# A change to a kernel

A Trainium2 kernel in raw Bass. Each change is traced through the code before it is run; then its result is given, and at the end why.

## The inputs

From the reference program:

~~~python
kernel_name = 'mk_gnn_ffn_d1_gnn_r32_d356f4'
~~~

The reference program's inputs, by name, type and shape:

~~~text
x: float32 [10000, 512]
src: int32 [10000]
dst: int32 [10000]
L0_gnn_W_self: float32 [3, 512, 512]
L0_gnn_W_neigh: float32 [3, 512, 512]
L0_gnn_b: float32 [3, 512]
L0_ffn_Wg: float32 [512, 8]
L0_ffn_W1: float32 [8, 512, 64]
L0_ffn_b1: float32 [8, 64]
L0_ffn_W2: float32 [8, 64, 512]
L0_ffn_b2: float32 [8, 512]
L0_ffn_ln_g: float32 [512]
L0_ffn_ln_b: float32 [512]
L0_ffn_out_g: float32 [512]
L0_ffn_out_b: float32 [512]
~~~

## The kernel

This version passes the check below. Parts that the changes do not touch are left out, as marked.

~~~python
from contextlib import ExitStack
import concourse.bass as bass
from concourse import mybir
ALU = mybir.AluOpType
ACT = mybir.ActivationFunctionType
AX = mybir.AxisListType
F32 = mybir.dt.float32
F16 = mybir.dt.float16
I32 = mybir.dt.int32
U32 = mybir.dt.uint32
P = 128
N = 10000
E = 10000
D = 512
KC = D // P
LAYERS = 3
EXPERTS = 8
HIDDEN = 64
EPT = P - 1
T = -(-E // EPT)
TN = -(-N // P)
# ... lines 22 to 28 stand in the diff
CARRY = 2.0 ** 14
WUP = 2.0 ** 12
LN_UP = 2.0 ** 10
H_UP = 2.0 ** 14
FF_UP = 2.0 ** 13
Y_LN, Y_H = 2.0 ** 8, 2.0 ** 13
ROOT_D = 22.63
class Tile:
    def __init__(self, U, j, k, run=0):
        self.U, self.j, self.k, self.run = U, j, k, run
# ... lines 39 to 46 left out
    def slot(self, ring):
        return self.k % ring
    def landed(self, ring):
        before = self.run * ((T + ring - 1 - self.k % ring) // ring)
        return 16 * (self.j * (self.U // ring) + self.k // ring + 1 + before)
def run_steps(eng, U, tiles, stages, begin, end, run=0):
    offs = [o for o, _ in stages]
    first = U if min(offs) >= 0 else U * (-(-(2 - min(offs)) // U))
    last = first + (tiles - 1 - max(max(offs), 0) - first) // U * U
    lo, hi = max(first, -(-begin // U) * U), min(last, end // U * U)
    def step(j, k, peeled):
        for off, f in stages:
            if not peeled or 0 <= k + off < tiles:
                f(Tile(U, j, k + off, run))
    if hi - lo < 2 * U:
        lo = hi = end
    for t in range(begin, lo):
        step(0, t, True)
    if lo < hi:
        with eng.Fori(lo // U, hi // U) as j:
            for k in range(U):
                step(j, k, False)
    for t in range(hi, end):
        step(0, t, True)
# ... lines 71 to 76 stand in the diff
def hold(eng, done, *waits):
    for _, n in waits:
        if not isinstance(n, int):
            eng.lower_val(n)
    eng.wait_ge(done, 1)
    for sem, n in waits:
        if not (isinstance(n, int) and n <= 0):
            eng.wait_ge(sem, n)
# ... lines 85 to 88 left out
        self.s2 = [sem(f"p0_s2{i}") for i in range(2)]
# ... lines 90 to 99 left out
        self.yhi = sem("p0_yhi")
        self.ylo = sem("p0_ylo")
        self.sp = sem("p0_own")
        self.sev = sem("p0_self")
# ... lines 104 to 110 left out
        self.s2 = [sem(f"s2{i}") for i in range(2)]
# ... lines 112 to 115 left out
        self.smat = sem("smat")
# ... lines 117 to 130 left out
        self.yhi = sem("yhi")
        self.ylo = sem("ylo")
        self.sp = sem("own")
        self.sev = sem("self")
# ... lines 135 to 181 left out
def build(nc, x, src, dst, W_self, W_neigh, b, Wg, W1, b1, W2, b2, ln_g, ln_b, out_g, out_b, out):
    with ExitStack() as ctx:
# ... lines 184 to 187 left out
        def sem(name):
            return ctx.enter_context(nc.semaphore(name))
# ... lines 190 to 194 left out
        info = dram("node_info", [N, 2], F32)
        table = dram("slot_table", [SLOTS, 2], F32)
        NAMES = ["n0", "s0", "n1", "s1", "n2", "s2", "w1", "w2"]
        WT = {n: sb(f"w_{n}", [P, 2, KC, D], F16) for n in NAMES}
        wg16 = sb("wg16", [P, KC, 2 * EXPERTS], F16)
        b2s = sb("b2s", [3 * EXPERTS, D], F16)
        raw = sb("raw", [P, 2, KC, D])
        sq = sb("sq", [P, KC, D])
        ups = sb("ups", [P, 16])
        downs = sb("downs", [P, 16])
        nrm = sb("nrm", [P, 16])
        cmax = sb("cmax", [P, 16])
        bias = sb("bias", [P, LAYERS, D])
        b1b = sb("b1b", [P, D])
        ogb = sb("ogb", [P, D])
        obb = sb("obb", [P, D])
        wgr = sb("wgr", [P, KC, EXPERTS])
        wgs = sb("wgs", [P, KC, EXPERTS])
        bgb = sb("bgb", [P, EXPERTS])
        b2r = sb("b2r", [3 * EXPERTS, D])
        b2h = sq[0:3 * EXPERTS, 3, 0:D // 2].bitcast(F16)
        sqb2 = sb("sqb2", [EXPERTS, D])
        rowmask = sb("rowmask", [3 * EXPERTS, 1])
        gcol = sb("gcol", [P, KC])
        bcol = sb("bcol", [P, KC])
        bmat = sb("bmat", [P, KC, P])
        small = sb("small", [P, 16])
        ones = sb("ones", [P, P])
        iden = sb("iden", [P, P])
        iden16 = sb("iden16", [P, P], F16)
        upper = sb("upper", [P, P])
        iota_i = sb("iota_i", [P, 3 * P], I32)
        iota_row = sb("iota_row", [P, P])
        iota127 = sb("iota127", [P, P])
        edge_no = sb("edge_no", [P, EPT])
        node_no_i = sb("node_no_i", [NP_, NF], I32)
        node_no = sb("node_no", [NP_, NF])
        tile128 = sb("tile128", [P, 1])
        rowval = sb("rowval", [P, 1])
        halfpow = sb("halfpow", [P, 2])
        mhalf2 = sb("mhalf2", [P, 2])
        expo = sb("expo", [P, 1], U32)
# ... lines 237 to 247 left out
        X = [sb(f"X{i}", [P, D]) for i in range(2)]
# ... lines 249 to 251 left out
        HH = [sb(f"HH{i}", [P, 2, D], F16) for i in range(2)]
        HT = [sb(f"HT{i}", [P, 2, KC, P], F16) for i in range(2)]
# ... lines 254 to 266 left out
        c2row = sb("c2row", [2, P], F16)
        b1s = sb("b1s", [2, D], F16)
        b1h = sq[0:2, 3, 0:D // 2].bitcast(F16)
        psA = [ps(f"psA{i}", [P, D]) for i in range(2)]
        psT = [ps(f"psT{i}", [P, 2, KC, P], F16) for i in range(2)]
        psY = [ps(f"psY{i}", [P, D]) for i in range(2)]
        psS = [ps(f"psS{i}", [P, D]) for i in range(2)]
        s_const = sem("s_const")
# ... lines 275 to 283 stand in the diff
        s_scale = sem("s_scale")
        s_whi = sem("s_whi")
        s_wlo = sem("s_wlo")
        s_bload = sem("s_bload")
        s_dv = sem("s_dv")
        s_pl = sem("s_pl")
        s_bm = sem("s_bm")
        s_ffb = sem("s_ffb")
        s_wgain = sem("s_wgain")
        s_epad = sem("s_epad")
        s_eload = sem("s_eload")
        s_tab = sem("s_tab")
        s_tabp = sem("s_tabp")
        s_infoz = sem("s_infoz")
        s_sc = [sem(f"s_scat{i}") for i in range(2)]
        s_nload = sem("s_nload")
        s_tload = sem("s_tload")
        s_tinit = sem("s_tinit")
        s_scat_in = sem("s_scat_in")
        s_scat_cp = sem("s_scat_cp")
        s_tables = sem("s_tables")
        def view(at, parts, n, dt=F32):
# ... lines 306 to 312 left out
        dstT = view(P * 18, P, 80, U32)
        infoT = view(P * 19, P, 160).rearrange("p (t two) -> p t two", two=2)
# ... lines 315 to 318 left out
        stot = view(P * 27, T, 1)
        smat = view(P * 28, T, NP_)
        iu = view(P * 29, T, 2 * T)
        NB = 0
        nI = view(NB, NP_, 2 * NF).rearrange("p (k two) -> p k two", two=2)
        nZ, nCZ, nR, nSL, nDG = (view(NB + P * (2 + i), NP_, NF) for i in range(5))
        Fj = view(NB + P * 7, NP_, T)
        S1 = view(NB + P * 8, NP_, T)
        slotT = view(P * 9, P, 80, U32)
        ndT = view(P * 10, P, 160).rearrange("p (t two) -> p t two", two=2)
        tI = view(P * 12, T, 2 * P).rearrange("p (k two) -> p k two", two=2)
        tA = view(P * 14, T, P)
        tB = view(P * 15, T, P)
# ... lines 332 to 335 left out
        C = {n: i for i, n in enumerate(NAMES)}
        CG, CB = 8, 9
        FINAL = 10
        NPREP = 10
        ctx.enter_context(nc.allow_non_contiguous_dma(reason="the layernorm's gain and bias, as columns"))
        block = ctx.enter_context(nc.Block())
        EX_ = EXPERTS
# ... lines 343 to 354 left out
        FH = [rawf[:, D * (2 + i):D * (3 + i)].bitcast(F16).rearrange("p (a n) -> p a n", a=2) for i in range(2)]
# ... lines 356 to 373 left out
        def products(eng, acc, lhs, w, stop=True):
            n = 0
            for c in range(KC):
                for a, bpart in ((0, 0), (0, 1), (1, 0)):
                    mm = eng.matmul(acc, lhs[:, a, c, :], w[:, bpart, c, :], start=(n == 0),
# ... lines 379 to 382 left out
        def _(sp):
# ... lines 384 to 390 left out
            sp.dma_start(info.rearrange("(p k) two -> p (k two)", p=NP_), zero).then_inc(s_tinit, 16)
            sp.dma_start(table.rearrange("(p k) two -> p k two", p=T), tinit).then_inc(s_tinit, 16)
            sp.dma_start(bcol[:, :], ln_b.rearrange("(c p) -> p c", p=P)).then_inc(s_bload, 16)
            sp.dma_start(gcol[:, :], ln_g.rearrange("(c p) -> p c", p=P)).then_inc(s_bload, 16)
            for l in range(LAYERS):
                sp.dma_start(bias[:, l, :], b[l, :].partition_broadcast(P)).then_inc(s_bload, 16)
            sp.dma_start(b1b[:, :], b1.rearrange("e h -> (e h)").partition_broadcast(P)).then_inc(s_bload, 16)
            sp.dma_start(ogb[:, :], out_g.partition_broadcast(P)).then_inc(s_bload, 16)
            sp.dma_start(obb[:, :], out_b.partition_broadcast(P)).then_inc(s_bload, 16)
# ... lines 400 to 406 stand in the diff
                to = raw[:, m % 2, :, :]
                if name == "w1":
                    for c in range(KC):
                        sp.dma_start(to[:, c, :].rearrange("p (e h) -> p e h", e=EX_),
                                     W1[:, c * P:(c + 1) * P, :].rearrange("e p h -> p e h")).then_inc(s_wload[m % 2], 16)
                elif name == "w2":
                    w2f = W2.rearrange("e h d -> (e h) d")
                    for c in range(KC):
                        sp.dma_start(to[:, c, :], w2f[c * P:(c + 1) * P, :]).then_inc(s_wload[m % 2], 16)
                else:
# ... lines 417 to 422 stand in the diff
                rows = P if not (isinstance(t.t, int) and t.t == TN - 1) else NLAST
                sp.dma_start(X[t.slot(2)][0:rows, :], x[bass.ds(t.t * P, rows), :]).then_inc(s.x[t.slot(2)], 16)
            def store(t):
                rows = P if not (isinstance(t.t, int) and t.t == TN - 1) else NLAST
                sp.wait_ge(s.yhi, (t + 1).n)
                sp.wait_ge(s.ylo, (t + 1).n)
# ... lines 429 to 435 stand in the diff
                if l == 2:
                    for i in range(2):
                        sp.wait_ge(q.s2[i], 16 * ((T + 1 - i) // 2))
                def load_self(t, s=s, l=l):
                    after(sp, s.r, (t + -1).n)
                    sp.dma_start(Sl[t.slot(2)][:, :], Sd[l - 1][bass.ds(t.t * P, P), :]).then_inc(s.xs[t.slot(2)], 16)
                def store_self(t, s=s, l=l):
                    sp.wait_ge(s.sev, (t + 1).n)
# ... lines 444 to 456 left out
        def _(pool):
            node_limit = pool.alloc_register("node_limit")
            slot_limit = pool.alloc_register("slot_limit")
# ... lines 460 to 462 left out
            def link(ins):
                n[0] += 1
                ins.then_inc(s_pl, 1)
                pool.wait_ge(s_pl, n[0])
# ... lines 467 to 483 left out
            link(pool.memset(rowmask[:, :], 1.0))
            pool.memset(rowmask[0:1, :], 1.0).then_inc(s_const, 1)
            def columns(index, value, to, limit, rows, i, at, count, copied):
                pool.tensor_copy(cpI[i][0:rows, 0:count], index[0:rows, bass.ds(at, count)]).then_inc(s_scat_cp, 1)
                pool.tensor_copy(cpV[i][0:rows, 0:count, :], value[0:rows, bass.ds(at, count), :]
                                 ).then_inc(s_scat_cp, 1)
                hold(pool, s_const, (s_scat_cp, copied))
                for k in range(count):
# ... lines 492 to 528 stand in the diff
                U = 4
                last = ph[l - 1]
                tiles = TN if l == 1 else T
                for i in range(2):
                    pool.wait_ge(last.ys[i], (2 if l == 3 else 1) * 16 * ((tiles + 1 - i) // 2))
                    if l == 1:
                        pool.wait_ge(last.s2[i], 16 * ((tiles + 1 - i) // 2))
# ... lines 536 to 581 left out
            def own(t):
                return Tile(t.U, t.j, t.k)
# ... lines 584 to 610 left out
            def put_out(t):
# ... lines 612 to 617 left out
                pool.indirect_dma_start(out[:, :], bass.IndirectOffsetOnAxis(ap=idx[2][i][:, 0:1], axis=0),
                                        OUT[i], None, bounds_check=node_limit, oob_is_err=False
                                        ).then_inc(f3.out[i], 16)
            run_tiles(pool, 8, T, [(3, rs_of), (4, norm), (-4, zr_of), (-1, hs_of), (-5, put_out), (7, gather),
                                   (5, by_node), (1, xob)], 2)
            for i in range(2):
# ... lines 624 to 631 stand in the diff
                after(act, s_cn, m)
# ... lines 633 to 645 stand in the diff
                act.wait_ge(s.rr, (t + 1).n)
                after(act, s.tr, (t + -1).n)
                act.activation(HH[i][:, 0, :], R[i][:, :], ACT.Copy, scale=LN_UP).then_inc(s.hhi, 1)
            def yhi(t, l):
                i = t.slot(2)
                s = ph[l]
                act.wait_ge(s.y, (t + 1).n)
                if not (isinstance(t.t, int) and t.t < 2):
# ... lines 654 to 660 stand in the diff
                if isinstance(t.t, int) and t.t == T - 1:
                    return
                act.wait_ge(s.agg, (t + 1).n)
                o = nxt.slot(GRING)
                act.wait_ge(s.g[o], nxt.landed(GRING))
                act.activation(G[o][0:1, 0:D], psA[0 if l == 3 else i][0:1, :], ACT.Copy, scale=1.0 / CARRY
# ... lines 667 to 691 left out
            def own(t):
                return Tile(t.U, t.j, t.k)
# ... lines 694 to 740 left out
        def _(dve):
            n = [0]
            def link(ins):
                n[0] += 1
                ins.then_inc(s_dv, 1)
                dve.wait_ge(s_dv, n[0])
# ... lines 747 to 761 left out
            def scales(c, k):
                dve.wait_ge(s_nrm, k)
                if c == C["w1"]:
                    link(dve.tensor_reduce(small[:, 2:3], b1b[:, :], AX.X, ALU.max, apply_absolute_value=True))
                    link(dve.tensor_scalar(nrm[:, c:c + 1], small[:, 2:3], 1.0 / 32, nrm[:, c:c + 1], ALU.mult, ALU.max))
                bits = nrm[:, c:c + 1].bitcast(U32)
                link(dve.tensor_scalar(expo[:, :], bits, 0x7F800000, None, ALU.bitwise_and))
                link(dve.tensor_scalar(downs[:, c:c + 1], expo[:, :].bitcast(F32), 0.5 / WUP, None, ALU.mult))
                link(dve.tensor_scalar(ups[:, c:c + 1].bitcast(U32), expo[:, :], 0x7F800000, None, ALU.bitwise_xor))
                return dve.tensor_scalar(ups[:, c:c + 1], ups[:, c:c + 1], WUP, None, ALU.mult)
# ... lines 772 to 804 left out
            link(dve.memset(infoT[:, 79:80, :], 0.0))
            link(dve.tensor_copy(colT[:, :], psA[1][:, 0:T]))
            link(dve.tensor_copy(infoT[:, 0:T, 0], psA[1][:, T:2 * T]))
            link(dve.tensor_copy(infoT[:, 0:T, 1], psA[1][:, 2 * T:3 * T]))
            link(dve.tensor_copy(dstT[:, 0:T], psA[1][:, 3 * T:4 * T]))
            dve.tensor_copy(srcT[:, :], psA[1][:, 4 * T:5 * T]).then_inc(s_scat_in, 1)
            dve.wait_ge(s_bload, 16 * 12)
# ... lines 812 to 890 stand in the diff
                dve.wait_ge(s.x[i], t.landed(2))
                after(dve, s.rr, (t + -1).n)
                dve.bn_stats(st6[:, :], X[i][:, :]).then_inc(s.r, 1)
                hold(dve, s_const, (s.r, (t + 1).n))
# ... lines 895 to 897 left out
                dve.tensor_scalar(ssm[:, i:i + 1], mv[:, i, 1:2], LN_EPS, None, ALU.add).then_inc(s.ss, 1)
            def norm0(t):
# ... lines 900 to 909 left out
            def turn(t, l):
                s = ph[l]
                i = t.slot(2)
                dve.wait_ge(s.tr, (t + 1).n)
                after(dve, s.sp, (t + -1).n)
                dve.tensor_copy(HT[i][:, :, :, :], psT[i][:, :, :, :]).then_inc(s.ht, 1)
            def ylo(t, l):
                s = ph[l]
                i = t.slot(2)
                dve.wait_ge(s.yhi, (t + 1).n)
                k = Y_LN / (WUP * LN_UP) if l == 0 else Y_H / (WUP * H_UP)
                dve.scalar_tensor_tensor(YB[i][:, D:2 * D], psY[i][:, :], k, YB[i][:, 0:D], ALU.mult, ALU.subtract
                                         ).then_inc(s.ylo, 1)
            def sev(t, l):
                s = ph[l]
                i = t.slot(2)
                dve.wait_ge(s.sp, (t + 1).n)
                if not (isinstance(t.t, int) and t.t < 2):
                    dve.wait_ge(s.s2[i], (t + -2).landed(2))
# ... lines 929 to 934 stand in the diff
                    dve.scalar_tensor_tensor(junk[0:NP_, c * T:(c + 1) * T], Fj, nR[:, at], S1, ALU.is_le, ALU.mult,
                                             accum_out=nSL[:, at]).then_inc(s_free, 1)
            def slots_by_node():
                dve.wait_ge(s_free, NF)
                link(dve.tensor_tensor(nSL, nSL, nR, ALU.add))
                link(dve.tensor_tensor(nSL, nSL, nZ, ALU.mult))
                link(dve.tensor_tensor(nSL, nSL, nI[:, :, 0], ALU.add))
                dve.tensor_scalar(nDG, nI[:, :, 1], 1.0, None, ALU.max).then_inc(s_tab, 1)
            def slots_turned():
                dve.wait_ge(s_tabp, 5)
                link(dve.tensor_copy(slotT[0:NF, :], psA[1][0:NF, 0:NP_]))
                link(dve.tensor_copy(ndT[0:NF, :, 0], psA[1][0:NF, NP_:2 * NP_]))
                dve.tensor_copy(ndT[0:NF, :, 1], psA[1][0:NF, 2 * NP_:3 * NP_]).then_inc(s_scat_in, 1)
            def slot_table_loaded():
                dve.wait_ge(s_tload, 16)
                link(dve.tensor_copy(tA, tI[:, :, 0]))
                dve.tensor_copy(tB, tI[:, :, 1]).then_inc(s_tab, 1)
            def tables():
                dve.wait_ge(s_tabp, 6)
                link(dve.tensor_copy(permf, psA[1][:, 0:T]))
                link(dve.tensor_copy(degf, psA[1][:, T:2 * T]))
                link(dve.tensor_copy(poutT[:, :], permf))
                link(dve.scalar_tensor_tensor(pinT[:, :], permf, float(N), permf, ALU.is_lt, ALU.mult))
                link(dve.reciprocal(invdeg[:, :], degf))
                for l in range(LAYERS):
                    c = C[f"n{l}"]
# ... lines 961 to 978 stand in the diff
                after(dve, s.agg, (t + (1 - GRING)).n)
                dve.tensor_scalar(Sm[i][:, :], iota_row[:, :], colT[:, bass.ds(t.t, 1)], rowval[:, 0:1],
                                  ALU.is_equal, ALU.mult).then_inc(s.smat, 1)
            def carry_lo(t, l):
                s = ph[l]
                i, o = t.slot(2), (t + 1).slot(GRING)
                if isinstance(t.t, int) and t.t == T - 1:
# ... lines 986 to 1025 left out
            def own(t):
                return Tile(t.U, t.j, t.k)
# ... lines 1028 to 1194 left out
        def _(pe):
            pe.wait_ge(s_const, 1)
            pe.wait_ge(s_constv, 1)
            def tp(o, i, rows):
                return pe.transpose(o, i, iden[0:rows, 0:rows])
            pe.wait_ge(s_tab, 1)
            tp(psA[1][0:1, 0:T], pm_col[:, 0:1], T).then_inc(s_tabp, 1)
            pe.wait_ge(s_tab, 2)
            tp(psA[1][0:T, 0:1], pm_row[0:1, 0:T], 1).then_inc(s_tabp, 1)
            pe.wait_ge(s_tab, 3)
            for k, a in enumerate((eCOL, eSLOT, eDEG, eDST, eSRC)):
# ... lines 1206 to 1221 stand in the diff
                    mm = pe.matmul(psA[0][:, :], ones[:, :], sq[:, c, :], start=(c == 0),
                                   stop=(c == KC - 1 and name != "w2"))
                if name == "w2":
# ... lines 1225 to 1240 stand in the diff
                pe.wait_ge(s.hhi, (t + 1).n)
                pe.wait_ge(s.hlo, (t + 1).n)
                after(pe, s.ht, (t + -1).n)
                for a in range(2):
                    for c in range(KC):
                        mm = pe.transpose(psT[i][:, a, c, :], HH[i][:, a, c * P:(c + 1) * P], iden16[:, :])
                mm.then_inc(s.tr, 1)
            def neigh(t, l):
                s = ph[l]
                i = t.slot(2)
                pe.wait_ge(s.ht, (t + 1).n)
                after(pe, s.ylo, (t + -1).n)
                products(pe, psY[i][:, :], HT[i], WT[f"n{l}"]).then_inc(s.y, 1)
            def own(t, l):
                s = ph[l]
# ... lines 1256 to 1272 stand in the diff
                g = t.slot(GRING)
                pe.wait_ge(s.g[g], t.landed(GRING))
                pe.wait_ge(s.smat, (t + 1).n)
                if isinstance(t.t, int) and t.t == 0:
# ... lines 1277 to 1287 left out
            def own(t):
                return Tile(t.U, t.j, t.k)
            def up(t):
# ... lines 1291 to 1297 left out
                mm = products(pe, psG[:, 0:EX_], HT[i], wg16.rearrange("p c (a e) -> p a c e", a=2))
                mm.then_inc(f3.pre, 1)
            def turn_h(t):
# ... lines 1301 to 1308 left out
                for a in range(2):
                    for c in range(KC):
                        mm = pe.transpose(psH[:, a, c, :], FH[i][:, a, c * P:(c + 1) * P], iden16[:, :])
                mm.then_inc(f3.th2, 1)
            def turn_x(t):
# ... lines 1314 to 1318 left out
                for a in range(2):
                    for c in range(KC):
                        mm = pe.transpose(psX[:, a, c, :], HH[i][:, a, c * P:(c + 1) * P], iden16[:, :])
# ... lines 1322 to 1351 left out
~~~

## The check

Each version is built for the chip and then run in the instruction-level simulator with its race detector on. The run must end, and the outputs must be finite and agree with the reference within bounds. A version can fail by a data race, a semaphore race, a deadlock, NaN or inf, wrong values, a read of memory that it has not written, or a refusal by the build. The simulator fills memory that was never written with NaN and refuses most reads of bytes that still belong to an earlier tile.

## Change 1, to the kernel above

~~~diff
--- before.py
+++ after.py
@@ -22,7 +22,14 @@
 NLAST = N - (TN - 1) * P
 NP_, NF = 80, N // 80
 SLOTS = T * P
-STEP_SLOTS, STEP_SCATTER, STEP_TABLES = 4, 34, 58
+N_FIRST = 2
+STEP_GATE = 26
+STEP_INFO = 12
+STEP_SLOTS = 16
+STEP_SCATTER = 44
+STEP_TABLES = 67
+def WSTEP(m):
+    return 2 + 4 * (m - N_FIRST)
 GRING = 4
 BIG = float(1 << 20)
 LN_EPS = 1e-5
@@ -71,6 +78,15 @@
 def run_tiles(eng, U, tiles, stages, run=0):
     offs = [o for o, _ in stages]
     run_steps(eng, U, tiles, stages, -max(max(offs), 0), tiles - min(min(offs), 0), run)
+def run_plan(eng, U, tiles, stages, jobs, windows=()):
+    offs = [o for o, _ in stages]
+    begin, end = -max(max(offs), 0), tiles - min(min(offs), 0)
+    cuts = sorted({begin, end} | {j[0] for j in jobs} | {e for w in windows for e in w[:2]})
+    for a, b in zip(cuts, cuts[1:]):
+        for at, f, arg in jobs:
+            if at == a:
+                f() if arg is None else f(arg)
+        run_steps(eng, U, tiles, stages + [(0, f) for x, y, f in windows if x <= a and b <= y], a, b)
 def after(eng, sem, n):
     if not (isinstance(n, int) and n <= 0):
         eng.wait_ge(sem, n)
@@ -275,9 +291,9 @@
         s_constv = sem("s_constv")
         s_wload = [sem(f"s_wload{i}") for i in range(2)]
         s_free = sem("s_free")
+        s_ranks = sem("s_ranks")
         s_sq = sem("s_sq")
         s_sqb = sem("s_sqb")
-        s_b1done = sem("s_b1done")
         s_cn = sem("s_cn")
         s_cmax = sem("s_cmax")
         s_nrm = sem("s_nrm")
@@ -400,7 +416,8 @@
             sp.dma_start(wgr[:, :, :], Wg.rearrange("(c p) e -> p c e", p=P)).then_inc(s_bload, 16)
             for i in range(3):
                 sp.dma_start(b2r[EX_ * i:EX_ * (i + 1), :], b2[:, :]).then_inc(s_bload, 16)
-            for m, name in enumerate(NAMES):
+            def load_weight(m):
+                name = NAMES[m]
                 if m >= 2:
                     sp.wait_ge(s_wlo, m - 1)
                     sp.wait_ge(s_whi, m - 1)
@@ -417,6 +434,8 @@
                     w, l = M_OF[name]
                     for c in range(KC):
                         sp.dma_start(to[:, c, :], w[l, c * P:(c + 1) * P, :]).then_inc(s_wload[m % 2], 16)
+            load_weight(0)
+            load_weight(1)
             s = ph[0]
             def load_x(t):
                 after(sp, s.rr, (t + -1).n)
@@ -429,7 +448,9 @@
                 sp.dma_start(Yd[0][bass.ds(t.t * P, rows), :], YB[t.slot(2)][0:rows, :]).then_inc(s.ys[t.slot(2)], 16)
                 sp.wait_ge(s.sev, (t + 1).n)
                 sp.dma_start(Sd0[bass.ds(t.t * P, rows), :], SB[t.slot(2)][0:rows, :]).then_inc(s.s2[t.slot(2)], 16)
-            run_tiles(sp, 2, TN, [(4, load_x), (0, store)])
+            run_plan(sp, 2, TN, [(4, load_x), (0, store)],
+                     [(-2, load_weight, 2), (-2, load_weight, 3)]
+                     + [(WSTEP(m - 1) + 1, load_weight, m) for m in range(4, len(NAMES))])
             for l in (1, 2):
                 s = ph[l]
                 q = ph[l - 1]
@@ -492,37 +513,47 @@
                     pool.indirect_dma_start(
                         to[:, :], bass.IndirectOffsetOnAxis(ap=cpI[i][0:rows, k:k + 1], axis=0),
                         cpV[i][0:rows, k, :], None, bounds_check=limit, oob_is_err=False).then_inc(s_sc[i], 16)
+            def largest_norm(m):
+                pool.wait_ge(s_cmax, m + 1)
+                pool.tensor_tensor(nrm[:, m:m + 1], cmax[:, m:m + 1], halfpow[:, 0:1], ALU.pow).then_inc(s_nrm, 1)
             pool.wait_ge(s_tinit, 32)
             pool.wait_ge(s_scat_in, 1)
-            for g in range(10):
+            for g in range(4):
                 if g >= 2:
                     pool.wait_ge(s_sc[g % 2], 128 * (g // 2))
                 columns(dstT, infoT, info, node_limit, P, g % 2, 8 * g, 8, 2 * (g + 1))
-                if g < NPREP - 1:
-                    pool.wait_ge(s_cmax, g + 1)
-                    pool.tensor_tensor(nrm[:, g:g + 1], cmax[:, g:g + 1], halfpow[:, 0:1], ALU.pow).then_inc(s_nrm, 1)
-            for i in range(2):
-                pool.wait_ge(s_sc[i], 640)
-            pool.dma_start(nI, info.rearrange("(p k) two -> p k two", p=NP_)).then_inc(s_nload, 16)
+                if g < N_FIRST:
+                    largest_norm(g)
             s = ph[0]
             def dev0(t):
                 pool.wait_ge(s.ss, (t + 1).n)
                 after(pool, s.rr, (t + -1).n)
                 pool.tensor_tensor(scl[:, t.slot(2):t.slot(2) + 1], ssm[:, t.slot(2):t.slot(2) + 1],
                                    halfpow[:, 1:2], ALU.pow).then_inc(s.sc, 1)
+            def info_columns(t):
+                i = t.slot(2)
+                pool.wait_ge(s_sc[i], (t + -2).landed(2) * 4 + 256)
+                columns(dstT, infoT, info, node_limit, P, i, t.t * 4 + 32, 4, t.t * 2 + 10)
+            def info_done():
+                for i in range(2):
+                    pool.wait_ge(s_sc[i], 640)
+                pool.dma_start(nI, info.rearrange("(p k) two -> p k two", p=NP_)).then_inc(s_nload, 16)
             def slot_columns(t):
                 g = t + -STEP_SCATTER
                 i = t.slot(2)
-                pool.wait_ge(s_sc[i], 640 if isinstance(g.t, int) and g.t < 2 else (g + -2).landed(2) * 4 + 640)
-                columns(slotT, ndT, table, slot_limit, NF, i, g.t * 4, 4, g.t * 2 + 22)
-            run_steps(pool, 2, TN, [(3, dev0)], -3, STEP_SCATTER)
-            pool.wait_ge(s_scat_in, 2)
-            run_steps(pool, 2, TN, [(3, dev0), (0, slot_columns)], STEP_SCATTER, STEP_SCATTER + 2)
-            run_steps(pool, 2, TN, [(3, dev0), (0, slot_columns)], STEP_SCATTER + 2, STEP_SCATTER + 20)
-            for i in range(2):
-                pool.wait_ge(s_sc[i], 1280)
-            pool.dma_start(tI, table.rearrange("(p k) two -> p k two", p=T)).then_inc(s_tload, 16)
-            run_steps(pool, 2, TN, [(3, dev0)], STEP_SCATTER + 20, TN)
+                pool.wait_ge(s_sc[i], (g + -2).landed(2) * 4 + 640)
+                columns(slotT, ndT, table, slot_limit, NF, i, g.t * 4, 4, g.t * 2 + 34)
+            def slot_columns_in():
+                pool.wait_ge(s_scat_in, 2)
+            def slot_columns_done():
+                for i in range(2):
+                    pool.wait_ge(s_sc[i], 1280)
+                pool.dma_start(tI, table.rearrange("(p k) two -> p k two", p=T)).then_inc(s_tload, 16)
+            run_plan(pool, 2, TN, [(3, dev0)],
+                     [(WSTEP(m) + 2, largest_norm, m) for m in range(N_FIRST, len(NAMES))]
+                     + [(STEP_GATE + 2, largest_norm, CG), (STEP_INFO, info_done, None),
+                        (STEP_SCATTER, slot_columns_in, None), (STEP_SCATTER + 20, slot_columns_done, None)],
+                     [(0, STEP_INFO, info_columns), (STEP_SCATTER, STEP_SCATTER + 20, slot_columns)])
             pool.wait_ge(s_tables, 1)
             for l in (1, 2, 3):
                 s = ph[l]
@@ -624,8 +655,9 @@
                 pool.wait_ge(f3.out[i], 16 * ((T + 1 - i) // 2))
         @block.scalar
         def _(act):
-            act.wait_ge(s_bload, 0 + 16 * 12)
-            for m, name in enumerate(NAMES):
+            act.wait_ge(s_bload, 16 * 12)
+            def squares(m):
+                name = NAMES[m]
                 act.wait_ge(s_wload[m % 2], 64 * (m // 2 + 1))
                 if name == "w1":
                     act.wait_ge(s_wgain, 1)
@@ -633,13 +665,18 @@
                 act.activation(sq[:, :, :], raw[:, m % 2, :, :], ACT.Square).then_inc(s_sq, 1)
                 if name == "w2":
                     act.activation(sqb2[:, :], b2r[0:EX_, :], ACT.Square).then_inc(s_sqb, 1)
+            def weight_hi(m):
                 act.wait_ge(s_scale, m + 1)
-                act.activation(WT[name][:, 0, :, :], raw[:, m % 2, :, :], ACT.Copy, scale=ups[:, m:m + 1]
+                act.activation(WT[NAMES[m]][:, 0, :, :], raw[:, m % 2, :, :], ACT.Copy, scale=ups[:, m:m + 1]
                                ).then_inc(s_whi, 1)
-            act.wait_ge(s_wgain, 2)
-            act.wait_ge(s_cn, 8)
-            act.activation(sq[:, 0, 0:KC * EX_].rearrange("p (c e) -> p c e", c=KC), wgs[:, :, :], ACT.Square
-                           ).then_inc(s_sq, 1)
+            def gate_squares():
+                act.wait_ge(s_wgain, 2)
+                act.wait_ge(s_cn, 8)
+                act.activation(sq[:, 0, 0:KC * EX_].rearrange("p (c e) -> p c e", c=KC), wgs[:, :, :], ACT.Square
+                               ).then_inc(s_sq, 1)
+            for m in range(N_FIRST):
+                squares(m)
+                weight_hi(m)
             s = ph[0]
             def hi0(t):
                 i = t.slot(2)
@@ -654,7 +691,10 @@
                     act.wait_ge(s.ys[i], (t + -2).landed(2))
                 k = Y_LN / (WUP * LN_UP) if l == 0 else Y_H / (WUP * H_UP)
                 act.activation(YB[i][:, 0:D], psY[i][:, :], ACT.Copy, scale=k).then_inc(s.yhi, 1)
-            run_tiles(act, 2, TN, [(2, hi0), (0, lambda t: yhi(t, 0))])
+            rest = range(N_FIRST, len(NAMES))
+            run_plan(act, 2, TN, [(2, hi0), (0, lambda t: yhi(t, 0))],
+                     [(WSTEP(m), squares, m) for m in rest] + [(WSTEP(m) + 3, weight_hi, m) for m in rest]
+                     + [(STEP_GATE, gate_squares, None)])
             def carry_hi(t, l):
                 s = ph[l]
                 i, nxt = t.slot(2), t + 1
@@ -812,79 +852,76 @@
             for c in range(KC):
                 link(dve.tensor_scalar(bmat[:, c, :], ones[:, :], bcol[:, c:c + 1], None, ALU.mult))
             dve.tensor_scalar(small[:, 0:1], ones[:, 0:1], 1.0, None, ALU.mult).then_inc(s_bm, 1)
-            for m, name in enumerate(NAMES):
-                w = raw[:, m % 2, :, :]
-                dve.wait_ge(s_wload[m % 2], 64 * (m // 2 + 1))
-                if name == "w1":
-                    dve.wait_ge(s_ffb, 1)
-                    dve.tensor_tensor(b1b[:, :], psA[1][:, :], b1b[:, :], ALU.add).then_inc(s_b1done, 1)
-                    dve.wait_ge(s_b1done, 1)
-                    dve.wait_ge(s_ffb, 2)
-                    link(dve.tensor_copy(bgb[:, :], psA[1][:, 0:EX_]))
-                    for c in range(KC):
-                        link(dve.tensor_scalar(w[:, c, :], w[:, c, :], gcol[:, c:c + 1], None, ALU.mult))
-                    dve.tensor_scalar(small[:, 0:1], ones[:, 0:1], 1.0, None, ALU.mult).then_inc(s_wgain, 1)
-                    for c in range(KC):
-                        link(dve.tensor_scalar(wgs[:, c, :], wgr[:, c, :], gcol[:, c:c + 1], None, ALU.mult))
-                    dve.tensor_scalar(small[:, 0:1], ones[:, 0:1], 1.0, None, ALU.mult).then_inc(s_wgain, 1)
+            def weight_norm(m):
                 dve.wait_ge(s_cn, m + 1)
                 link(dve.tensor_reduce(cmax[:, m:m + 1], psA[0][:, :], AX.X, ALU.max))
                 dve.tensor_scalar(cmax[:, m:m + 1], cmax[:, m:m + 1], 1e-30, None, ALU.max).then_inc(s_cmax, 1)
+            def weight_scale(m):
                 scales(m, m + 1).then_inc(s_scale, 1)
+            def weight_lo(m):
                 dve.wait_ge(s_scale, m + 1)
                 dve.wait_ge(s_whi, m + 1)
-                dve.scalar_tensor_tensor(WT[name][:, 1, :, :].rearrange("p c n -> p (c n)"),
-                                         w.rearrange("p c n -> p (c n)"), ups[:, m:m + 1],
-                                         WT[name][:, 0, :, :].rearrange("p c n -> p (c n)"),
+                parts = WT[NAMES[m]]
+                dve.scalar_tensor_tensor(parts[:, 1, :, :].rearrange("p c n -> p (c n)"),
+                                         raw[:, m % 2, :, :].rearrange("p c n -> p (c n)"), ups[:, m:m + 1],
+                                         parts[:, 0, :, :].rearrange("p c n -> p (c n)"),
                                          ALU.mult, ALU.subtract).then_inc(s_wlo, 1)
-            dve.wait_ge(s_cn, 9)
-            link(dve.tensor_reduce(cmax[:, CG:CG + 1], psA[0][:, 0:EX_], AX.X, ALU.max))
-            dve.tensor_scalar(cmax[:, CG:CG + 1], cmax[:, CG:CG + 1], 1e-30, None, ALU.max).then_inc(s_cmax, 1)
-            link(scales(CG, 9))
-            link(dve.tensor_scalar(wg16[:, :, 0:EX_], wgs[:, :, :], ups[:, CG:CG + 1], None, ALU.mult))
-            link(dve.scalar_tensor_tensor(wg16[:, :, EX_:2 * EX_], wgs[:, :, :], ups[:, CG:CG + 1],
-                                          wg16[:, :, 0:EX_], ALU.mult, ALU.subtract))
-            c1 = C["w1"]
-            link(dve.tensor_scalar(small[:, 3:4], nrm[:, c1:c1 + 1], ROOT_D, small[:, 2:3], ALU.mult, ALU.add))
-            link(dve.tensor_scalar(small[:, 3:4], small[:, 3:4], 1.0, None, ALU.max))
-            link(dve.tensor_scalar(expo[:, :], small[:, 3:4].bitcast(U32), 0x7F800000, None, ALU.bitwise_and))
-            link(dve.tensor_scalar(downs[:, CB:CB + 1], expo[:, :].bitcast(F32), 0.5 / FF_UP, None, ALU.mult))
-            link(dve.tensor_scalar(ups[:, CB:CB + 1].bitcast(U32), expo[:, :], 0x7F800000, None, ALU.bitwise_xor))
-            link(dve.tensor_scalar(ups[:, CB:CB + 1], ups[:, CB:CB + 1], FF_UP, None, ALU.mult))
-            link(dve.memset(c2row[:, :], CARRY))
-            link(dve.tensor_scalar(sq[0:2, 0, :], b1b[0:2, :], ups[0:2, c1:c1 + 1], LN_UP / CARRY, ALU.mult, ALU.mult))
-            link(dve.tensor_copy(b1h, sq[0:2, 0, :]))
-            link(dve.tensor_tensor(sq[0:2, 1, :], sq[0:2, 0, :], b1h, ALU.subtract))
-            link(dve.tensor_scalar(sq[0:2, 2, :], b1h, iden[0:2, 0:1], None, ALU.mult))
-            link(dve.scalar_tensor_tensor(b1s[:, :], sq[0:2, 1, :], iden[0:2, 1:2], sq[0:2, 2, :], ALU.mult, ALU.add))
-            c2 = C["w2"]
-            link(dve.tensor_scalar(downs[:, FINAL:FINAL + 1], downs[:, CB:CB + 1], downs[:, c2:c2 + 1], None, ALU.mult))
-            link(dve.tensor_scalar(ups[:, CB:CB + 1], ups[:, CB:CB + 1], 0.5, None, ALU.mult))
-            for c in (CG, c1, C["s0"]):
-                link(dve.tensor_scalar(downs[:, c:c + 1], downs[:, c:c + 1], 1.0 / LN_UP, None, ALU.mult))
-            for name in ("s1", "s2"):
-                c = C[name]
-                link(dve.tensor_scalar(downs[:, c:c + 1], downs[:, c:c + 1], 1.0 / H_UP, None, ALU.mult))
-            link(dve.tensor_scalar(b2h, b2r[:, :], ups[0:24, c2:c2 + 1], None, ALU.mult))
-            lo24 = sq[0:24, 1, :]
-            hi24 = sq[0:24, 2, :]
-            link(dve.scalar_tensor_tensor(lo24, b2r[:, :], ups[0:24, c2:c2 + 1], b2h, ALU.mult, ALU.subtract))
-            link(dve.tensor_scalar(hi24, b2h, rowmask[:, 0:1], None, ALU.mult))
-            link(dve.tensor_scalar(small[0:24, 4:5], rowmask[:, 0:1], -1.0, 1.0, ALU.mult, ALU.add))
-            link(dve.scalar_tensor_tensor(b2s[:, :], lo24, small[0:24, 4:5], hi24, ALU.mult, ALU.add))
-            link(dve.tensor_scalar(smat, ones[0:T, 0:NP_], stot, None, ALU.mult))
-            link(dve.tensor_copy(iu[:, 0:T], iden[0:T, 0:T]))
-            link(dve.tensor_copy(iu[:, T:2 * T], upper[0:T, 0:T]))
-            dve.wait_ge(s_nload, 16)
-            link(dve.tensor_scalar(nZ, nI[:, :, 0], 0.0, None, ALU.is_equal))
-            link(dve.tensor_tensor_scan(nCZ, ones[0:NP_, 0:NF], nZ, 0.0, ALU.mult, ALU.add))
-            dve.tensor_copy(small[0:NP_, 5:6], nCZ[:, NF - 1:NF]).then_inc(s_tab, 1)
-            dve.wait_ge(s_tabp, 4)
-            link(dve.tensor_copy(small[0:NP_, 6:7], psA[1][0:NP_, 0:1]))
-            link(dve.tensor_scalar(S1, psA[1][0:NP_, 1:1 + T], 1.0, None, ALU.add))
-            link(dve.tensor_tensor(Fj, iota127[0:NP_, 0:T], psA[1][0:NP_, 1 + T:1 + 2 * T], ALU.subtract))
-            link(dve.tensor_tensor(nR, nCZ, nZ, ALU.subtract))
-            link(dve.tensor_scalar(nR, nR, small[0:NP_, 6:7], None, ALU.add))
+            def gain():
+                m = C["w1"]
+                w = raw[:, m % 2, :, :]
+                dve.wait_ge(s_wload[m % 2], 64 * (m // 2 + 1))
+                dve.wait_ge(s_ffb, 2)
+                link(dve.tensor_tensor(b1b[:, :], psA[1][:, :], b1b[:, :], ALU.add))
+                link(dve.tensor_copy(bgb[:, :], psA[0][:, 0:EX_]))
+                for c in range(KC):
+                    link(dve.tensor_scalar(w[:, c, :], w[:, c, :], gcol[:, c:c + 1], None, ALU.mult))
+                dve.tensor_scalar(small[:, 0:1], ones[:, 0:1], 1.0, None, ALU.mult).then_inc(s_wgain, 1)
+                for c in range(KC):
+                    link(dve.tensor_scalar(wgs[:, c, :], wgr[:, c, :], gcol[:, c:c + 1], None, ALU.mult))
+                dve.tensor_scalar(small[:, 0:1], ones[:, 0:1], 1.0, None, ALU.mult).then_inc(s_wgain, 1)
+            def gate_norm():
+                dve.wait_ge(s_cn, 9)
+                link(dve.tensor_reduce(cmax[:, CG:CG + 1], psA[0][:, 0:EX_], AX.X, ALU.max))
+                dve.tensor_scalar(cmax[:, CG:CG + 1], cmax[:, CG:CG + 1], 1e-30, None, ALU.max).then_inc(s_cmax, 1)
+            def gate_parts():
+                link(scales(CG, 9))
+                link(dve.tensor_scalar(wg16[:, :, 0:EX_], wgs[:, :, :], ups[:, CG:CG + 1], None, ALU.mult))
+                link(dve.scalar_tensor_tensor(wg16[:, :, EX_:2 * EX_], wgs[:, :, :], ups[:, CG:CG + 1],
+                                              wg16[:, :, 0:EX_], ALU.mult, ALU.subtract))
+                c1 = C["w1"]
+                link(dve.tensor_scalar(small[:, 3:4], nrm[:, c1:c1 + 1], ROOT_D, small[:, 2:3], ALU.mult, ALU.add))
+                link(dve.tensor_scalar(small[:, 3:4], small[:, 3:4], 1.0, None, ALU.max))
+                link(dve.tensor_scalar(expo[:, :], small[:, 3:4].bitcast(U32), 0x7F800000, None, ALU.bitwise_and))
+                link(dve.tensor_scalar(downs[:, CB:CB + 1], expo[:, :].bitcast(F32), 0.5 / FF_UP, None, ALU.mult))
+                link(dve.tensor_scalar(ups[:, CB:CB + 1].bitcast(U32), expo[:, :], 0x7F800000, None, ALU.bitwise_xor))
+                link(dve.tensor_scalar(ups[:, CB:CB + 1], ups[:, CB:CB + 1], FF_UP, None, ALU.mult))
+                link(dve.memset(c2row[:, :], CARRY))
+                link(dve.tensor_scalar(sq[0:2, 0, :], b1b[0:2, :], ups[0:2, c1:c1 + 1], LN_UP / CARRY, ALU.mult, ALU.mult))
+                link(dve.tensor_copy(b1h, sq[0:2, 0, :]))
+                link(dve.tensor_tensor(sq[0:2, 1, :], sq[0:2, 0, :], b1h, ALU.subtract))
+                link(dve.tensor_scalar(sq[0:2, 2, :], b1h, iden[0:2, 0:1], None, ALU.mult))
+                link(dve.scalar_tensor_tensor(b1s[:, :], sq[0:2, 1, :], iden[0:2, 1:2], sq[0:2, 2, :], ALU.mult, ALU.add))
+                c2 = C["w2"]
+                link(dve.tensor_scalar(downs[:, FINAL:FINAL + 1], downs[:, CB:CB + 1], downs[:, c2:c2 + 1], None, ALU.mult))
+                link(dve.tensor_scalar(ups[:, CB:CB + 1], ups[:, CB:CB + 1], 0.5, None, ALU.mult))
+                for c in (CG, c1):
+                    link(dve.tensor_scalar(downs[:, c:c + 1], downs[:, c:c + 1], 1.0 / LN_UP, None, ALU.mult))
+                for name in ("s1", "s2"):
+                    c = C[name]
+                    link(dve.tensor_scalar(downs[:, c:c + 1], downs[:, c:c + 1], 1.0 / H_UP, None, ALU.mult))
+                link(dve.tensor_scalar(b2h, b2r[:, :], ups[0:24, c2:c2 + 1], None, ALU.mult))
+                lo24 = sq[0:24, 1, :]
+                hi24 = sq[0:24, 2, :]
+                link(dve.scalar_tensor_tensor(lo24, b2r[:, :], ups[0:24, c2:c2 + 1], b2h, ALU.mult, ALU.subtract))
+                link(dve.tensor_scalar(hi24, b2h, rowmask[:, 0:1], None, ALU.mult))
+                link(dve.tensor_scalar(small[0:24, 4:5], rowmask[:, 0:1], -1.0, 1.0, ALU.mult, ALU.add))
+                link(dve.scalar_tensor_tensor(b2s[:, :], lo24, small[0:24, 4:5], hi24, ALU.mult, ALU.add))
+            for m in range(N_FIRST):
+                weight_norm(m)
+                weight_scale(m)
+                weight_lo(m)
+            c = C["s0"]
+            link(dve.tensor_scalar(downs[:, c:c + 1], downs[:, c:c + 1], 1.0 / LN_UP, None, ALU.mult))
             s = ph[0]
             def stats0(t):
                 i = t.slot(2)
@@ -929,6 +966,22 @@
                 c = C[f"s{l}"]
                 dve.scalar_tensor_tensor(SB[i][:, :], psS[i][:, :], downs[:, c:c + 1], bias[:, l, :],
                                          ALU.mult, ALU.add).then_inc(s.sev, 1)
+            def unplaced_nodes():
+                link(dve.tensor_scalar(smat, ones[0:T, 0:NP_], stot, None, ALU.mult))
+                link(dve.tensor_copy(iu[:, 0:T], iden[0:T, 0:T]))
+                link(dve.tensor_copy(iu[:, T:2 * T], upper[0:T, 0:T]))
+                dve.wait_ge(s_nload, 16)
+                link(dve.tensor_scalar(nZ, nI[:, :, 0], 0.0, None, ALU.is_equal))
+                link(dve.tensor_tensor_scan(nCZ, ones[0:NP_, 0:NF], nZ, 0.0, ALU.mult, ALU.add))
+                dve.tensor_copy(small[0:NP_, 5:6], nCZ[:, NF - 1:NF]).then_inc(s_tab, 1)
+            def node_ranks():
+                dve.wait_ge(s_tabp, 4)
+                link(dve.tensor_copy(small[0:NP_, 6:7], psA[1][0:NP_, 0:1]))
+                link(dve.tensor_scalar(S1, psA[1][0:NP_, 1:1 + T], 1.0, None, ALU.add))
+                link(dve.tensor_tensor(Fj, iota127[0:NP_, 0:T], psA[1][0:NP_, 1 + T:1 + 2 * T], ALU.subtract))
+                link(dve.tensor_tensor(nR, nCZ, nZ, ALU.subtract))
+                dve.tensor_scalar(nR, nR, small[0:NP_, 6:7], None, ALU.add).then_inc(s_ranks, 1)
+                dve.wait_ge(s_ranks, 1)
             def free_slots(t):
                 for c in range(5):
                     at = bass.ds((t + -STEP_SLOTS).t * 5 + c, 1)
@@ -961,18 +1014,18 @@
                     link(dve.tensor_scalar(invs[:, l, :], invdeg[:, :], downs[:, c:c + 1],
                                            WUP / (Y_LN if l == 0 else Y_H), ALU.mult, ALU.mult))
                 dve.tensor_scalar(small[:, 0:1], ones[:, 0:1], 1.0, None, ALU.mult).then_inc(s_tables, 1)
-            rows0 = [(2, norm0), (0, lambda t: ylo(t, 0)), (1, lambda t: turn(t, 0)), (3, stats0),
-                     (0, lambda t: sev(t, 0))]
-            run_steps(dve, 2, TN, rows0, -3, STEP_SLOTS)
-            run_steps(dve, 2, TN, rows0 + [(0, free_slots)], STEP_SLOTS, STEP_SLOTS + NF // 5)
-            slots_by_node()
-            run_steps(dve, 2, TN, rows0, STEP_SLOTS + NF // 5, STEP_SCATTER - 1)
-            slots_turned()
-            run_steps(dve, 2, TN, rows0, STEP_SCATTER - 1, STEP_TABLES)
-            slot_table_loaded()
-            run_steps(dve, 2, TN, rows0, STEP_TABLES, STEP_TABLES + 2)
-            tables()
-            run_steps(dve, 2, TN, rows0, STEP_TABLES + 2, TN)
+            rest = range(N_FIRST, len(NAMES))
+            run_plan(dve, 2, TN,
+                     [(2, norm0), (0, lambda t: ylo(t, 0)), (1, lambda t: turn(t, 0)), (3, stats0),
+                      (0, lambda t: sev(t, 0))],
+                     [(WSTEP(m) + 2, weight_norm, m) for m in rest] + [(WSTEP(m) + 3, weight_scale, m) for m in rest]
+                     + [(WSTEP(m) + 4, weight_lo, m) for m in rest]
+                     + [(WSTEP(C["w1"]), gain, None), (STEP_GATE + 2, gate_norm, None),
+                        (STEP_GATE + 3, gate_parts, None), (STEP_SLOTS - 2, unplaced_nodes, None),
+                        (STEP_SLOTS, node_ranks, None), (STEP_SLOTS + NF // 5, slots_by_node, None),
+                        (STEP_SCATTER - 1, slots_turned, None), (STEP_TABLES, slot_table_loaded, None),
+                        (STEP_TABLES + 2, tables, None)],
+                     [(STEP_SLOTS, STEP_SLOTS + NF // 5, free_slots)])
             def one_hot(t, l):
                 s = ph[l]
                 i = t.slot(GRING)
@@ -1206,16 +1259,19 @@
                 mm = tp(psA[1][:, k * T:(k + 1) * T], a, T)
             mm.then_inc(s_tabp, 1)
             pe.wait_ge(s_bm, 1)
-            for m, name in enumerate(NAMES):
-                if name == "w1":
-                    pe.wait_ge(s_wload[m % 2], 64 * (m // 2 + 1))
-                    for c in range(KC):
-                        mm = pe.matmul(psA[1][:, :], bmat[:, c, :], raw[:, m % 2, c, :], start=(c == 0), stop=(c == KC - 1))
-                    mm.then_inc(s_ffb, 1)
-                    pe.wait_ge(s_b1done, 1)
-                    for c in range(KC):
-                        mm = pe.matmul(psA[1][:, 0:EX_], bmat[:, c, :], wgr[:, c, :], start=(c == 0), stop=(c == KC - 1))
-                    mm.then_inc(s_ffb, 1)
+            def bias_products():
+                m = C["w1"]
+                pe.wait_ge(s_ranks, 1)
+                pe.wait_ge(s_wload[m % 2], 64 * (m // 2 + 1))
+                for c in range(KC):
+                    mm = pe.matmul(psA[1][:, :], bmat[:, c, :], raw[:, m % 2, c, :], start=(c == 0), stop=(c == KC - 1))
+                mm.then_inc(s_ffb, 1)
+                pe.wait_ge(s_cmax, m)
+                for c in range(KC):
+                    mm = pe.matmul(psA[0][:, 0:EX_], bmat[:, c, :], wgr[:, c, :], start=(c == 0), stop=(c == KC - 1))
+                mm.then_inc(s_ffb, 1)
+            def square_sums(m):
+                name = NAMES[m]
                 pe.wait_ge(s_sq, m + 1)
                 after(pe, s_cmax, m)
                 for c in range(KC):
@@ -1225,16 +1281,29 @@
                     pe.wait_ge(s_sqb, 1)
                     mm = pe.matmul(psA[0][:, :], ones[0:EX_, :], sqb2[:, :], start=False, stop=True)
                 mm.then_inc(s_cn, 1)
-            pe.wait_ge(s_sq, 9)
-            pe.wait_ge(s_cmax, 8)
-            for c in range(KC):
-                mm = pe.matmul(psA[0][:, 0:EX_], ones[:, :], sq[:, 0, EX_ * c:EX_ * (c + 1)], start=(c == 0),
-                               stop=(c == KC - 1))
-            mm.then_inc(s_cn, 1)
-            pe.wait_ge(s_tab, 4)
-            pe.matmul(psA[1][0:NP_, 0:1], upper[0:NP_, 0:NP_], small[0:NP_, 5:6], start=True, stop=True)
-            pe.matmul(psA[1][0:NP_, 1:1 + 2 * T], smat, iu, start=True, stop=True).then_inc(s_tabp, 1)
-            pe.wait_ge(s_wlo, 8)
+            def gate_sums():
+                pe.wait_ge(s_sq, 9)
+                pe.wait_ge(s_cmax, 8)
+                for c in range(KC):
+                    mm = pe.matmul(psA[0][:, 0:EX_], ones[:, :], sq[:, 0, EX_ * c:EX_ * (c + 1)], start=(c == 0),
+                                   stop=(c == KC - 1))
+                mm.then_inc(s_cn, 1)
+            def counts_before():
+                pe.wait_ge(s_tab, 4)
+                pe.matmul(psA[1][0:NP_, 0:1], upper[0:NP_, 0:NP_], small[0:NP_, 5:6], start=True, stop=True)
+                pe.matmul(psA[1][0:NP_, 1:1 + 2 * T], smat, iu, start=True, stop=True).then_inc(s_tabp, 1)
+            def turn_nodes():
+                pe.wait_ge(s_tab, 5)
+                for k, a in enumerate((nSL, node_no[:, :], nDG)):
+                    mm = tp(psA[1][0:NF, k * NP_:(k + 1) * NP_], a, NP_)
+                mm.then_inc(s_tabp, 1)
+            def turn_slots():
+                pe.wait_ge(s_tab, 6)
+                tp(psA[1][:, 0:T], tA, T)
+                tp(psA[1][:, T:2 * T], tB, T).then_inc(s_tabp, 1)
+            for m in range(N_FIRST):
+                square_sums(m)
+            pe.wait_ge(s_wlo, N_FIRST)
             def turn(t, l):
                 s = ph[l]
                 i = t.slot(2)
@@ -1256,17 +1325,13 @@
                 i = t.slot(2)
                 after(pe, s.sev, (t + -1).n)
                 products(pe, psS[i][:, :], HT[i], WT[f"s{l}"]).then_inc(s.sp, 1)
-            rows0 = [(0, lambda t: neigh(t, 0)), (1, lambda t: turn(t, 0)), (0, lambda t: own(t, 0))]
-            run_steps(pe, 2, TN, rows0, -1, STEP_SCATTER - 2)
-            pe.wait_ge(s_tab, 5)
-            for k, a in enumerate((nSL, node_no[:, :], nDG)):
-                mm = tp(psA[1][0:NF, k * NP_:(k + 1) * NP_], a, NP_)
-            mm.then_inc(s_tabp, 1)
-            run_steps(pe, 2, TN, rows0, STEP_SCATTER - 2, STEP_TABLES + 1)
-            pe.wait_ge(s_tab, 6)
-            tp(psA[1][:, 0:T], tA, T)
-            tp(psA[1][:, T:2 * T], tB, T).then_inc(s_tabp, 1)
-            run_steps(pe, 2, TN, rows0, STEP_TABLES + 1, TN)
+            run_plan(pe, 2, TN, [(0, lambda t: neigh(t, 0)), (1, lambda t: turn(t, 0)), (0, lambda t: own(t, 0))],
+                     [(WSTEP(m) + 1, square_sums, m) for m in range(N_FIRST, len(NAMES))]
+                     + [(WSTEP(C["w1"]) - 1, bias_products, None), (STEP_GATE + 1, gate_sums, None),
+                        (STEP_SLOTS - 1, counts_before, None), (STEP_SCATTER - 2, turn_nodes, None),
+                        (STEP_TABLES + 1, turn_slots, None)])
+            pe.wait_ge(s_wlo, len(NAMES))
+            pe.wait_ge(s_tables, 1)
             def aggregate(t, l):
                 s = ph[l]
                 i = t.slot(2)
~~~

### Trace

1. Hunks in order.
 - Constants: N_FIRST=2, GATE 26, INFO 12, SLOTS 16, SCATTER 44, TABLES 67; `WSTEP(m)` gives 2, 6, 10, 14, 18, 22 for m=2..7.
 - `run_plan`: cuts the phase-0 loop at jobs and windows.
 - Semaphores: `s_ranks` added, `s_b1done` removed.
 - SP: weights 0 and 1 loaded first; 2 and 3 at step -2; 4..7 at 7, 11, 15, 19, into `raw[m%2]`.
 - Pool: info scatter split into 4 groups of 8 and 12 of 4; norms become jobs; slot scatter renumbered.
 - Scalar: `squares`, `weight_hi`, `gate_squares` become jobs on `raw`, `sq`, `WT`.
 - Vector: norm, scale, lo, gain, gate, node tables become jobs; psA[0], psA[1], `downs`, `ups`.
 - TensorE: sums and transposes become jobs; the gate bias product moves from psA[1] to psA[0]; a final wait on `s_tables` appears.

2. `run_plan` mechanics. T=79, TN=79. A job runs when `at == a`, and the end cut is never an `a`; the latest job, 69, is below 79, so none is lost. All begins (-4, -3, -2, -1) precede their jobs. For the vector engine, [29,41) gives lo=30, hi=40: step 29 peeled, a loop 30..39, step 40 peeled. [69,79) gives lo=70, hi=min(74,78)=74, a loop of two trips, then 74..78 peeled. The last tile stays static, so `t.t == TN - 1` still selects NLAST rows. `link` uses a build-time count, and the jobs sit outside `Fori`, so the count remains valid.

3. Info scatter. Does the semaphore arithmetic cover 80 columns?
 - Groups g=0..3 cover 0..31; each slot gets 2*8*16=256.
 - `info_columns` t=0: wait `(t + -2).landed(2) * 4 + 256` = 0+256. t=2: 320, and one group added 4*16=64. t=11: columns 76..79; its wait is for t=9, 5*64+256=576. Finally 256+6*64=640, matching `info_done`.
 - `s_scat_cp`: 8 after the prefix, 10 for t=0, 32 for t=11; slot g=0 asks for 34. The slot scatter goes 640 + 10*64 = 1280.
 - Every wait equals all increments issued so far on that semaphore, so the Trainium skill's warning about two DMAs sharing one semaphore does not bite: no partial count is being read.

4. `raw` reuse. Can load m overwrite a slot still read? `load_weight` waits `s_wlo >= m-1` and `s_whi >= m-1`, so both parts of weight m-2 are finished; its squares precede weight_hi, which depends on them through the s_cn, s_cmax, s_nrm, s_scale chain. TensorE also reads raw[0] for w1 (m=6), but the next load there would be m=8, which does not exist in the preparation. The vector engine lost its direct `s_wload` wait for every weight but w1, yet `weight_lo` waits `s_whi`, and scalar waited `s_wload` first. Closed transitively.

5. `sq` reuse. `after(act, s_cn, m)` makes squares m wait for the sums of m-1. `gate_squares` waits `s_cn >= 8`; `gate_parts` writes sq only after `gate_norm` waited `s_cn >= 9`. Count of s_sq: 8 weights plus the gate = 9, as `gate_sums` asks.

6. psA[0] with the new user. The gate bias product writes after `pe.wait_ge(s_cmax, m)` with m=6, so weight_norm(5) has read. The vector engine copies it to `bgb` after `s_ffb >= 2`. Could square_sums(6) overwrite before that copy? It waits `s_sq >= 7`, from squares(6), which waits `s_wgain >= 1`, incremented after the linked `bgb` copy. Closed. Neither product changes s_cn, so weight_norm(6) still waits for 7.

7. psA[1]. Order: counts_before (TensorE 15) writes after `s_tab` 4; node_ranks (vector 16) reads and raises `s_ranks` last; `bias_products` (17) waits `s_ranks`; gain (18) reads psA[1] through a `link`; turn_nodes (42) waits `s_tab` 5, raised at vector step 41, after gain in that stream; turn_slots waits 6, raised after slots_turned. `s_tabp` goes 3, 4, 5, 6 as waited. The first layer-1 aggregate follows `pe.wait_ge(s_tables, 1)`, after `tables` read psA[1]. `unplaced_nodes` is linked up to the `s_tab` increment. Phase 0 itself uses psT, psY, psS, which are other PSUM tensors.

8. Deadlock: do jobs wait against the stage order? Vector step t needs TensorE turn(t+1) at its step t and scalar yhi(t) at step t; TensorE step t needs vector and scalar results of step t-1. Pool step t needs stats0(t+3) of vector step t; vector needs pool from t-1.
 - First weight in phase 0, m=2: load at SP -2 (needs prefix `s_wlo` 1), squares at 2, sums at 3, norm at vector 4, pool at 4, scale at 5, hi at scalar 5, lo at 6. Each step waits only for work earlier in that order. Scalar's hi at 5 waits for the scale at vector 5, while vector steps up to 4 need scalar only up to 4.
 - Middle, m=4: load at SP 7 waits lo(2) at vector 6; SP has x tiles 0..10 issued, while vector needs 0..8.
 - w1, m=6: load at SP 15 waits lo(4) at vector 14; bias at TensorE 17 waits vector 16; vector 18 runs `weight_lo(5)` and then `gain`; squares(6) at scalar 18 wait gain, and vector steps through 17 need scalar only through 17. Load 7 at SP 19 waits lo(5) at vector 18.
 - Gate: 26 scalar, 27 TensorE, 28 vector then pool, 29 vector.
 - Nodes: pool 12 runs norm(4), satisfied by vector 12, then `info_done`; vector 14 waits `s_nload`. Slots 41, 42, 43, pool 44, pool 64, vector 67, TensorE 68, vector 69. No cycle.

9. The prefix. TensorE square_sums(1) needs squares(1), after weight_hi(0), after scale(0), after pool norm(0), which follows only group 0's scatter issue. Pool's waits at g=2 and 3 are for DMAs. Progress holds. `pe.wait_ge(s_wlo, N_FIRST)` covers n0 and s0, the only weights layer 0 multiplies; `s_wlo` 8 precedes the rest.

10. Values. downs for s0 is divided by LN_UP before `sev`, and `gate_parts` dropped s0 from its list, so it is scaled once. `b1b` gains its product before scales(6) reads it; `small[:, 2:3]` lives until step 29 and jobs between write columns 0, 5, 6. `tables` reads downs of n0..n2, final since step 17. free_slots runs 25 steps of 5, which is 125 = NF, and `nR` is complete after `dve.wait_ge(s_ranks, 1)`.

11. Aliasing. Weight work now overlaps node-table work in time. The body of `view` and the definition of `junk` are left out, so whether a low view shares bytes with `sq` or another weight buffer cannot be read. `stot` and dstT were already live across the old weight preparation, which speaks against `raw`; for offsets below P*16 nothing printed decides. This remains a residual risk of a race, not a finding.

12. New names and operands. `s_b1done` has no printed user left. Closures take m as an argument and read `s` before later reassignment. No instruction type is new; the moved product's [128,8] output fits psA[0]'s bank.

13. Weighing: no printed line yields a fault. The riskiest new access is the gate bias product into psA[0] amid square sums; it closes on `pe.wait_ge(s_cmax, m)` before it and the `s_wgain` wait behind `bgb` after it. The unseen `view` placement is the main doubt, and could show as a data race. Forecast: the version passes.

Verdict before the run: it passes the check (chance of passing: 83 in 100).

### Result

The version passed the check.

## Why change 1 passed

A near version failed with a data race:

~~~text
PsumBankConflict: PSUM bank conflict (core 0): PE WRITE(psA1) and the earlier DVE READ(psA1) both use PSUM bank 1, partitions 0-31, and nothing orders them: the earlier instruction is DVE instruction #241 and engine PE is only synchronized with DVE instructions through #232.
Prior Instruction I-5199 : DVE TensorTensor wait:S[s_dv]>=70 out=[dt.float32@area_set+896:[[12288, 80], [1, 79]]] in=[dt.float32@iota127_set:[[128, 80], [1, 79]], dt.float32@psA1_set+80:[[512, 80], [1, 79]]] op=AluOpType.subtract  update:S[s_dv]++1
[cut]
~~~

From that version to this one:

~~~diff
--- before.py
+++ after.py
@@ -292,4 +292,5 @@
         s_wload = [sem(f"s_wload{i}") for i in range(2)]
         s_free = sem("s_free")
+        s_ranks = sem("s_ranks")
         s_sq = sem("s_sq")
         s_sqb = sem("s_sqb")
@@ -980,5 +981,6 @@
                 link(dve.tensor_tensor(Fj, iota127[0:NP_, 0:T], psA[1][0:NP_, 1 + T:1 + 2 * T], ALU.subtract))
                 link(dve.tensor_tensor(nR, nCZ, nZ, ALU.subtract))
-                link(dve.tensor_scalar(nR, nR, small[0:NP_, 6:7], None, ALU.add))
+                dve.tensor_scalar(nR, nR, small[0:NP_, 6:7], None, ALU.add).then_inc(s_ranks, 1)
+                dve.wait_ge(s_ranks, 1)
             def free_slots(t):
                 for c in range(5):
@@ -1260,4 +1262,5 @@
             def bias_products():
                 m = C["w1"]
+                pe.wait_ge(s_ranks, 1)
                 pe.wait_ge(s_wload[m % 2], 64 * (m // 2 + 1))
                 for c in range(KC):
~~~

The easiest place to break was psA[1], where the w1 bias product at TensorE step 17 now follows the node-table reads at vector step 16. The last compute instruction of `node_ranks` carries `.then_inc(s_ranks, 1)`, its psA[1] reads being `link`ed (completed) before that. `bias_products` opens with `pe.wait_ge(s_ranks, 1)`, so its matmul cannot start before those reads end.

The near version had neither line. Its last psA[1] read, the `Fj` subtract (DVE #241), was unordered with a later TensorE write; TensorE had followed the vector engine only through #232. That write is cut from the message and is likely the first matmul of `bias_products`. A `link` holds only the vector engine itself. `pe.wait_ge(s_cmax, m)` comes after the psA[1] matmuls, so it could not help.

In the kernel before the change, the bias products ran before the node tables. The next psA[1] write after those reads waited on `pe.wait_ge(s_tab, 5)`, which comes after them.

The rule: accesses by two engines to one PSUM bank and quadrant need an order. It comes from the message, and the Trainium skill agrees: one bank and quadrant hit by two engines at once is a hardware error. This version on a chip: not run.

The trace in hindsight. The forecast was right. Step 7 decided it: `bias_products` waits `s_ranks`, raised last in `node_ranks`. Step 13 called the psA[0] product the riskiest, whereas the near version broke on psA[1].

Step 10 has two false details. "jobs between write columns 0, 5, 6": `small[:, 2:3]` is written at vector step 21 and read at 29, while those columns are written at 14, 16, 18 and 69, so no printed job in between writes `small`. "final since step 17": n2 is m=4, scaled at 10+3=13; 17 is s2. Neither alters the result.

Step 11 rested on the left-out `view` and `junk`. The message puts `Fj` at `area_set+896`, which is P*7, so that view lies in neither `raw` nor `sq`; the pass settles the rest for the simulator only.

To carry over. When preparation work is moved into a running loop and a PSUM bank gets a new succession of users, check for each new TensorE write that a semaphore increment that shows the other engine's last access to the bank complete (such as one on that access or on a later compute instruction of that engine, not one on a bare trailing nop) is waited on before that write; a reader waiting on its own semaphore by itself orders nothing for TensorE.
